# A change to a kernel

A Trainium2 kernel in raw Bass. Each change is traced through the code before it is run; then its result is given, and at the end why.

## The inputs

The reference program's inputs, by name, type and shape:

~~~text
x: float32 [32, 100, 256]
ctx_1024: float32 [32, 361, 256]
L0_xattn_Wq: float32 [256, 256]
L0_xattn_bq: float32 [256]
L0_xattn_Wkv: float32 [256, 512]
L0_xattn_bkv: float32 [512]
L0_ffn_centroids: float32 [8, 256]
L0_ffn_ln_g: float32 [8, 256]
L0_ffn_ln_b: float32 [8, 256]
L0_ffn_w1: float32 [8, 1024, 256]
L0_ffn_b1: float32 [8, 1024]
L0_ffn_w2: float32 [8, 256, 1024]
L0_ffn_b2: float32 [8, 256]
L1_xattn_Wq: float32 [256, 256]
L1_xattn_bq: float32 [256]
L1_xattn_Wk: float32 [256, 256]
L1_xattn_bk: float32 [256]
L1_xattn_Wv: float32 [256, 256]
L1_xattn_bv: float32 [256]
L1_xattn_Wo: float32 [256, 256]
L1_xattn_bo: float32 [256]
L1_xattn_g0: float32 [256]
L1_xattn_b0: float32 [256]
L1_xattn_g1: float32 [256]
L1_xattn_b1: float32 [256]
L1_ffn_Wg: float32 [8, 256]
L1_ffn_W1: float32 [8, 1024, 256]
L1_ffn_b1: float32 [8, 1024]
L1_ffn_Wo: float32 [256, 512]
L1_ffn_bo: float32 [256]
~~~

## The kernel

This version passes the check below. Parts that the changes do not touch are left out, as marked.

~~~python
from contextlib import ExitStack
import concourse.bass as bass
from concourse import mybir
ALU = mybir.AluOpType
ACT = mybir.ActivationFunctionType
F32 = mybir.dt.float32
BF16 = mybir.dt.bfloat16
F32R = mybir.dt.float32r
I32 = mybir.dt.int32
AX_X = mybir.AxisListType.X
NB, LQ, LK, D = 32, 100, 361, 256
DC = D // 128
LKP = LK + LK % 2
# ... lines 14 to 27 left out
KEPT = {"before": [LQ, LQ], "ones": [128, 128], "run": [128, E, NB], "pref": [LQ, E], "tile_no": [128, NTMAX],
        "tok_no": [LQ, 1], "ident": [128, 128]}
class Batch:
    def __init__(self, r, p, low):
        self.r, self.p, self.low = r, p, low
# ... lines 33 to 40 left out
def fixed(b):
    return Batch(b // 2, b % 2, b)
# ... lines 43 to 45 left out
def run_steps(engine, step):
    def peeled(t):
        step(fixed(t + 2).plus(-2), 0 <= t + 1 < NB, t + 2 < NB, 0 <= t < NB, 0 <= t - 1 < NB)
# ... lines 49 to 63 left out
        self.engine, self.sem, self.base, self.n = engine, sem, 0, 0
# ... lines 65 to 72 left out
def attention(nc, layer, t, env):
    H = 16 if layer == 0 else 8
    HD = D // H
    HT = ROWS // HD
    PER = DC * HT
    VW = 32 if layer == 0 else 64
    HG = 128 // VW
    NG = H // HG
    NP = H // 2
# ... lines 82 to 88 left out
    def place(pos):
        r, t = pos // PER, pos % PER
        return slice(ROWS * r, ROWS * r + ROWS), t // HT, t % HT
# ... lines 92 to 94 left out
    POS = {head_at(pos): pos for pos in range(H)}
    sems = []
    with ExitStack() as ctx:
        def sb(name, shape, dt=F32):
            return ctx.enter_context(nc.sbuf_tensor(tag + name, shape, dt))
        def sem(name):
            return stage_semaphore(nc, sems, tag + name)
        wq = sb("wq", [128, DC, D])
        bq = sb("bq", [128, DC])
        bk = sb("bk", [128, DC])
        bvb = sb("bvb", [LQ, D])
        ident = sb("ident", [128, 128])
# ... lines 107 to 112 left out
        ct = [sb(f"ct{p}", [128, DC, LKP]) for p in range(2)]
        ch = [sb(f"ch{p}", [128, DC, LKP], F32R) for p in range(2)]
        cl = [sb(f"cl{p}", [128, DC, LKP], F32R) for p in range(2)]
        wkh, wkl, wvh, wvl = (sb(n, [128, DC, D], F32R) for n in ("wkh", "wkl", "wvh", "wvl"))
# ... lines 117 to 126 left out
        V = [sb(f"V{p}", [128, 3, H, VW]) for p in range(2)]
        mx = sb("mx", [LQ, H], BF16)
        mxr = sb("mxr", [LQ, DC, 128], BF16)
        mxT = sb("mxT", [128, DC, LQ], BF16)
        MXM = sb("MXM", [128, DC, HT, LQ], BF16) if layer == 0 else mxT[:].unsqueeze(2)
        Pr = sb("Pr", [128, 3, H * LQ])
        wk, wv = (Pr[:, k, 0:DC * D].rearrange("p (c d) -> p c d", c=DC) for k in range(2))
        avs = sb("avs", [128, NG, LQ])
        oT = avs
        rs = sb("rs", [LQ, H])
        o = sb("o", [LQ, D])
        st = sb("st", [LQ, 6])
        NL = 2 if layer == 0 else 4
        APPLIED = (0, 1) if layer == 0 else (0, 3)
        mv = [sb(f"mv{k}", [LQ, 2]) for k in range(NL)]
        ve = [sb(f"ve{k}", [LQ, 1]) for k in range(NL)]
        rstd = [sb(f"rstd{k}", [LQ, 2 if layer == 0 and k == 1 else 1]) for k in range(NL)]
        nmr = [sb(f"nmr{k}", [LQ, 1]) for k in range(NL)]
        if layer == 0:
            xp = sb("xp", [LQ, D])
            var2 = sb("var2", [LQ, 1])
            rstd2 = sb("rstd2", [LQ, 1])
        keep = sb("keep", [LQ, D])
        rows = sb("rows", [128, DC, E])
        if layer == 1:
            wo = sb("wo", [128, DC, D])
            g0b, b0b, g1b, b1b, bob = (sb(n, [LQ, D]) for n in ("g0b", "b0b", "g1b", "b1b", "bob"))
            qtok = [sb(f"qtok{p}", [LQ, D]) for p in range(2)]
            o1 = sb("o1", [LQ, D])
            o2 = sb("o2", [LQ, D])
            o3 = sb("o3", [LQ, D])
            yg = [sb(f"yg{p}", [LQ, D]) for p in range(2)]
            gidx = [sb(f"gidx{p}", [LQ, 1], I32) for p in range(2)]
        ST = ctx.enter_context(nc.psum_tensor(tag + "ST", [128, GROUPS, 512], F32))
        SM = ctx.enter_context(nc.psum_tensor(tag + "SM", [128, 2, 512], F32))
# ... lines 162 to 167 stand in the diff
        cl_ready = sem("cl_ready")
        AFF = (RC + DC) * LQ
        loaded = sem("loaded")
        rest_loaded = sem("rest_loaded")
        xp_ready = sem("xp_ready")
        x_loaded = sem("x_loaded")
        x_rest_loaded = sem("x_rest_loaded")
        ct_loaded = [sem(f"ct_loaded{p}") for p in range(2)]
        pads_set = sem("pads_set")
        xh_ready = sem("xh_ready")
        xT_ps = sem("xT_ps")
        xT_sb = sem("xT_sb")
        q_ps = sem("q_ps")
        k_ps = sem("k_ps")
        v_ps = sem("v_ps")
        qf_ready = sem("qf_ready")
        q_hi_ready = sem("q_hi_ready")
        q_lo_ready = sem("q_lo_ready")
        ql_ready = sem("ql_ready")
        kt_ready = sem("kt_ready")
        kl_ready = sem("kl_ready")
        qm_ready = sem("qm_ready")
        k_evac = sem("k_evac")
# ... lines 191 to 205 left out
        var_ready = [sem(f"var_ready{k}") for k in range(NL)]
        rstd_ready = [sem(f"rstd_ready{k}") for k in range(NL)]
        nmr_ready = [sem(f"nmr_ready{k}") for k in range(NL)]
        var2_ready = sem("var2_ready")
        rstd2_ready = sem("rstd2_ready")
        attended_ready = sem("attended_ready")
        x_done = sem("x_done")
        qtok_biased = sem("qtok_biased")
        bias_ready = sem("bias_ready")
        keep_ready = sem("keep_ready")
        keep_stored = sem("keep_stored")
        x_stored = sem("x_stored")
        w1_loaded = sem("w1_loaded")
        dve_own = [sem(f"dve_own{k}") for k in range(3)]
        dve_turns = sem("dve_turns")
        pool_turns = env["pool_turns"]
        o1_ready = sem("o1_ready")
        o3_ready = sem("o3_ready")
        x3_ready = sem("x3_ready")
        oT_ps = sem("oT_ps")
        oT_sb = sem("oT_sb")
        wo_ps = sem("wo_ps")
        wo_used = sem("wo_used")
# ... lines 229 to 235 stand in the diff
        if layer == 0:
            rest += [(env["kept"][n], t[n]) for n in KEPT]
        if layer == 1:
            rest += [(wo, t["wo"])]
            rest += [(w, t[n].partition_broadcast(LQ))
                     for w, n in ((g0b, "g0"), (b0b, "b0"), (g1b, "g1"), (b1b, "b1"), (bob, "bo"))]
        FIRST_LOADED = 16 * len(first)
        REST_LOADED = 16 * len(rest)
        block = ctx.enter_context(nc.Block())
        @block.sync
        def _(sp):
            def load(b):
                if b.low >= 2:
                    sp.wait_ge(cl_ready, b.count(1, -1))
                sp.dma_start(ct[b.p][:], t["ctx"][bass.ds(b.at, 1)].rearrange("o p c k -> p (o c) k")
                             ).then_inc(ct_loaded[b.p], 16)
            def store(b):
                sp.wait_ge(keep_ready, b.count(1, 1))
                sp.dma_start(t["keep"][bass.ds(b.at * LQ, LQ), :], keep[:]).then_inc(keep_stored, 16)
                if layer == 1:
# ... lines 256 to 265 stand in the diff
            for dst, src in rest:
                sp.dma_start(dst[:], src).then_inc(rest_loaded, 16)
            if layer == 0:
                sp.dma_start(X[0:LQ, 4:NB], t["x"][4:NB].rearrange("b q d -> q b d")).then_inc(x_rest_loaded, 16)
            for b in range(2, AHEAD):
                load(fixed(b))
            with sp.Fori(0, E) as i:
                for p in range(2):
                    load(Batch(i, p, p).plus(AHEAD))
                    store(Batch(i, p, p))
                sp.dma_start(env["w1"][:, bass.ds(i, 1)].rearrange("p o c f -> p (o c f)"),
                             t["w1"][:, bass.ds(i, 1)].rearrange("p o c f -> p (o c f)")).then_inc(w1_loaded, 16)
            with sp.Fori(E, (NB - 6) // 2) as i:
                for p in range(2):
                    load(Batch(i, p, p).plus(AHEAD))
                    store(Batch(i, p, p))
            for b in range(NB - 6, NB):
                if b + AHEAD < NB:
                    load(fixed(b + AHEAD))
                store(fixed(b))
            sp.wait_ge(keep_stored, 16 * NB)
            if layer == 1:
                sp.wait_ge(x_stored, 16 * NB)
            sp.wait_ge(w1_loaded, 16 * E)
        @block.tensor
        def _(pe):
# ... lines 292 to 296 left out
            def project_k(b, h):
# ... lines 298 to 301 left out
                summed(M1[:, 0:LKP], [(w(wkh), x(ch)), (w(wkh), x(cl)), (w(wkl), x(ch))]).then_inc(k_ps, 1)
            def project_v(b, kt, M, c0):
# ... lines 304 to 308 left out
                return summed(M[0:n, c0:c0 + D], [(x(ch), w(wvh)), (x(ch), w(wvl)), (x(cl), w(wvh))])
            def first_k(b):
                pe.wait_ge(cl_ready, b.count(1, 1))
                project_k(b, 0)
            def front(b):
# ... lines 314 to 318 left out
                for c in range(DC):
                    last = nc.tensor.transpose(M0[:, c * LQ:(c + 1) * LQ], xh[:, c * 128:(c + 1) * 128],
                                               ident[0:LQ, 0:LQ])
# ... lines 322 to 324 left out
            def project(b):
                pe.wait_ge(xT_sb, b.count(1, 1))
                for h in range(DC):
                    for c in range(DC):
                        last = nc.tensor.matmul(M0[:, h * LQ:(h + 1) * LQ], wq[:, c, h * 128:(h + 1) * 128],
# ... lines 330 to 335 left out
            def project_first(b):
                pe.wait_ge(qf_ready, b.count(1, 1))
                last = project_v(b, 0, M0, 0)
                if layer == 1:
                    for c in range(DC):
                        last = nc.tensor.transpose(M0[0:LQ, D + c * 128:D + (c + 1) * 128], qf[:, c, :], ident[:])
                last.then_inc(v_ps, 1)
            def score_rows(b, j):
# ... lines 344 to 347 left out
                for half in range(2):
                    rows, chunk, m = place(half * NP + j)
                    last = nc.tensor.matmul(SM[0:LQ, half, 0:LKP], QM[b.p][rows, chunk, m, :], KT[b.p][rows, chunk, :],
# ... lines 351 to 379 left out
            def values(b, kt):
                n = KTILES[kt][1]
                pe.wait_ge(exp_done, b.count(NS, kt + 1))
                for g in range(NG):
                    for j in range(HG):
                        h = g * HG + j
                        last = nc.tensor.matmul(M0[VW * j:VW * (j + 1), g * LQ:(g + 1) * LQ],
                                                V[b.p][0:n, kt, h, :], Pr[0:n, kt, POS[h] * LQ:(POS[h] + 1) * LQ],
                                                start=(kt == 0 and g == 0), stop=(kt == 2 and g == NG - 1))
                return last
            def out_transposes(b, out, routed):
                if out:
                    pe.wait_ge(o1_ready, b.count(1, 1))
                    for c in range(DC):
                        last = nc.tensor.transpose(M1[:, c * LQ:(c + 1) * LQ], o1[:, c * 128:(c + 1) * 128],
                                                   ident[0:LQ, 0:LQ])
                if routed:
                    src = keep if layer else xp
                    pe.wait_ge(xp_ready if layer == 0 else keep_ready, b.count(1, 1 - LAG))
                    for c in range(DC):
                        last = nc.tensor.transpose(M1[:, (RC + c) * LQ:(RC + c + 1) * LQ],
                                                   src[:, c * 128:(c + 1) * 128], ident[0:LQ, 0:LQ])
# ... lines 402 to 420 left out
            def start_k(nxt, nxt2, prev, tail):
# ... lines 422 to 424 left out
                first_k(nxt2)
            def step(b, fr, ahead, back, tail):
                nxt, nxt2, prev = b.plus(1), b.plus(2), b.plus(-1)
                def rows_of(*pairs):
# ... lines 429 to 439 left out
                rows_of(*((0,), ())[layer])
# ... lines 441 to 443 left out
                rows_of(*((1,), (0,))[layer])
                if back:
                    scores(b, 1)
                rows_of(*((2,), (1,))[layer])
                if back:
                    free_m0(nxt, fr)
                    values(b, 0)
                rows_of(*((3,), ())[layer])
                if back:
                    scores(b, 2)
                rows_of(*((4,), (2,))[layer])
                if tail:
                    if fr:
                        pe.wait_ge(v_evac, nxt.count(2, 1))
                    out_transposes(prev, layer == 1, prev.low >= LAG)
                if back:
                    values(b, 1)
                rows_of(*((5,), ())[layer])
                if tail:
                    out_product(prev, layer == 1, prev.low >= LAG)
                if back:
                    values(b, 2).then_inc(av_ps, 1)
                rows_of(*((6,), (3,))[layer])
                if ahead:
                    start_k(nxt, nxt2, prev, tail)
                rows_of(*((7,), ())[layer])
                if back:
                    pe.wait_ge(avs_copied, b.count(1, 1))
# ... lines 472 to 479 stand in the diff
            if layer == 1:
                for b in (NB, NB + 1):
                    pe.wait_ge(wo_used, b)
                    out_transposes(fixed(b), False, True)
                    out_product(fixed(b), False, True)
        @block.scalar
        def _(act):
            def copy_k(b, h):
                act.wait_ge(kl_ready, b.count(1))
                act.wait_ge(k_ps, b.count(2, h + 1))
                nc.scalar.activation(KF[:, h, :], M1[:, 0:LKP], ACT.Identity, bias=bk[:, h:h + 1]
                                     ).then_inc(k_evac, 1)
            def split_k(b):
                act.wait_ge(k_evac, b.count(2, 2))
                if b.low >= 2:
                    act.wait_ge(st_ps, b.count(NS, -NS))
                nc.scalar.activation(KT[b.p][:], KF[:], ACT.Copy).then_inc(kt_ready, 1)
                act.wait_ge(qf_ready, b.count(1, 1))
                if layer == 0:
                    nc.scalar.activation(q_hi[:], qf[:], ACT.Copy).then_inc(q_hi_ready, 1)
                else:
                    nc.scalar.activation(QM[b.p][:, :, 0, :], qf[:], ACT.Copy).then_inc(qm_ready, 1)
            def high_context(b):
                act.wait_ge(ct_loaded[b.p], b.r * 16 + 16)
                if b.low >= 2:
                    act.wait_ge(v_ps, b.count(2, -2))
                nc.scalar.activation(ch[b.p][:], ct[b.p][:], ACT.Copy).then_inc(ch_ready, 1)
            def copy_v(b, kt, M, c0):
                n = KTILES[kt][1]
                return nc.scalar.activation(V[b.p][0:n, kt, :, 0:HD],
                                            M[0:n, c0:c0 + D].rearrange("p (h d) -> p h d", h=H), ACT.Copy)
# ... lines 511 to 538 left out
            def projected(b):
# ... lines 540 to 542 left out
                for h in range(DC):
                    last = nc.scalar.activation(qf[:, h, :], M0[:, h * LQ:(h + 1) * LQ], ACT.Identity,
                                                bias=bq[:, h:h + 1])
# ... lines 546 to 572 left out
            def step(b, fr, ahead, back, tail):
                if fr:
                    front(b.plus(1))
                if ahead:
                    high_context(b.plus(2))
# ... lines 578 to 585 left out
                for s in range(NS):
                    if back:
                        n = KTILES[s][1]
                        act.wait_ge(st_ps, b.count(NS, s + 1))
                        nc.scalar.activation(Pr[0:n, s, :].rearrange("p (r q) -> p r q", r=GROUPS),
                                             ST[0:n, :, 0:PER * LQ], ACT.Exp, scale=SCALE).then_inc(exp_done, 1)
                    if fr and s == 0:
                        values_out(b.plus(1))
                    if tail and layer == 0 and s == 1:
                        attended_rows(b.plus(-1))
                    if tail and s == 2:
                        prev = b.plus(-1)
                        copy_out(prev, 0, RC + DC if prev.low >= LAG else DC)
                    if tail and layer == 0 and s == 2:
                        kept(b.plus(-1))
                    if ahead and s == 2:
                        input_rows(b.plus(2))
                if back:
                    act.wait_ge(av_ps, b.count(1, 1))
                    act.wait_ge(avt_ps, b.count(1))
                    nc.scalar.activation(avs[:], M0[:, 0:NG * LQ].rearrange("p (g q) -> p g q", g=NG), ACT.Copy
                                         ).then_inc(avs_copied, 1)
                if ahead:
# ... lines 609 to 619 stand in the diff
            run_steps(act, step)
            if layer == 1:
                copy_out(fixed(NB), DC, 2 * DC)
                kept(fixed(NB - 1))
                copy_out(fixed(NB + 1), DC, 2 * DC)
        @block.gpsimd
        def _(pool):
            def wait_apart():
                pool.sem_inc(pool_turns, 1)
            def power(k, b):
                pool.wait_ge(var_ready[k], b.count(1, 1))
                if k in APPLIED:
                    pool.wait_ge(xh_ready if k == 0 else keep_ready, b.count(1))
                n = rstd[k].shape[1]
                nc.gpsimd.tensor_tensor(rstd[k][:], ve[k][:].to_broadcast([LQ, n]), powers[:, 0:n], ALU.pow
                                        ).then_inc(rstd_ready[k], 1)
                if k in APPLIED:
                    pool.wait_ge(rstd_ready[k], b.count(1, 1))
                    wait_apart()
                    if layer == 0 and k == 1:
                        nc.gpsimd.tensor_scalar(var2[:], mv[k][:, 1:2], rstd[k][:, 1:2], LN_EPS, ALU.mult, ALU.add
                                                ).then_inc(var2_ready, 1)
                    nc.gpsimd.tensor_scalar(nmr[k][:], mv[k][:, 0:1], rstd[k][:, 0:1], -1.0, ALU.mult, ALU.mult
# ... lines 643 to 682 left out
            def low_parts(b):
# ... lines 684 to 686 left out
                nc.gpsimd.tensor_tensor(KL[b.p][:], KF[:], KT[b.p][:], ALU.subtract).then_inc(kl_ready, 1)
                if layer == 0:
# ... lines 689 to 691 left out
                    nc.gpsimd.tensor_tensor(qf[:], qf[:], q_hi[:], ALU.subtract).then_inc(q_lo_ready, 1)
            def low_context(b):
                pool.wait_ge(ch_ready, b.count(1, 1))
                if b.low >= 2:
                    pool.wait_ge(v_ps, b.count(2, -2))
                nc.gpsimd.tensor_tensor(cl[b.p][:], ct[b.p][:], ch[b.p][:], ALU.subtract).then_inc(cl_ready, 1)
            def masked_low(b):
                if b.low >= 1:
                    pool.wait_ge(st_ps, b.count(NS))
                if layer == 1:
                    pool.wait_ge(qm_ready, b.count(1, 1))
                    nc.gpsimd.tensor_tensor(QL[:, :, 0, :], qf[:], QM[b.p][:, :, 0, :], ALU.subtract
# ... lines 704 to 706 left out
                nc.gpsimd.tensor_tensor(
                    QL[:], qf[:].unsqueeze(2).to_broadcast([128, DC, HT, LQ]),
                    mask[:].unsqueeze(1).unsqueeze(3).to_broadcast([128, DC, HT, LQ]), ALU.mult).then_inc(ql_ready, 1)
            def masked_max(b):
# ... lines 711 to 713 left out
                nc.gpsimd.tensor_tensor(
                    MXM[:], mxT[:].unsqueeze(2).to_broadcast([128, DC, HT, LQ]),
                    mask_bf[:].unsqueeze(1).unsqueeze(3).to_broadcast([128, DC, HT, LQ]), ALU.mult).then_inc(mxm_ready, 1)
# ... lines 717 to 720 left out
            def step(b, fr, ahead, back, tail):
# ... lines 722 to 735 left out
                if ahead and layer == 1:
                    if tail:
                        pool.wait_ge(o1_ready, prev.count(1, 1))
                    low_context(nxt2)
# ... lines 740 to 742 left out
                    power(0, nxt2)
                if ahead and layer == 0:
                    low_context(nxt2)
                if tail and layer == 0:
                    attended_twice(prev)
                if ahead and layer == 1 and nxt2.low + 1 < NB:
                    gather_rows(nxt2.plus(1))
                if fr:
                    masked_low(nxt)
                if ends:
                    power(3, prev2)
                if fr and layer == 0:
                    value_bias(nxt)
                if fr and layer == 1:
                    query_bias(nxt)
                if ahead and layer == 1 and nxt2.low + 1 < NB:
                    gather(nxt2.plus(1))
                if back and layer == 1:
                    queries_added(b)
            if layer == 1:
                for b in range(2):
                    gather_rows(fixed(b))
                    gather(fixed(b))
# ... lines 766 to 773 stand in the diff
                nc.gpsimd.memset(V[p][:, :, :, HD:HD + 1], 1.0)
            if layer == 0:
                nc.gpsimd.tensor_copy(mask_bf[:], mask[:])
# ... lines 777 to 783 stand in the diff
                power(2, fixed(NB - 1))
                residual1(fixed(NB - 1))
                power(3, fixed(NB - 1))
        @block.vector
        def _(dve):
            V_ = nc.vector
            link = Links(dve, dve_own[0])
            def wait_apart():
                dve.sem_inc(dve_turns, 1)
            def norm_stats(k, b, src):
                moments(src)
                variance(k, b)
            def moments(src):
                wait_apart()
                link.counted(V_.bn_stats(st[:], src))
            def variance(k, b):
                link.settled()
                if k in APPLIED:
                    dve.wait_ge(nmr_ready[k], b.count(1))
                wait_apart()
                link(V_.bn_aggr(mv[k][:], st[:]))
                V_.tensor_scalar(ve[k][:], mv[k][:, 1:2], LN_EPS, None, ALU.add).then_inc(var_ready[k], 1)
            def rstd_of(k, b):
# ... lines 807 to 809 left out
            def input_stats(b):
                if layer == 1:
                    dve.wait_ge(yg_loaded[b.p], b.r * 16 + 16)
                    V_.scalar_tensor_tensor(xrow(b), yg[b.p][:], env["alpha"][:, bass.ds(b.at, 1)], xrow(b),
                                            ALU.mult, ALU.add).then_inc(x2_done, 1)
                    dve.wait_ge(x2_done, b.count(1, 1))
                norm_stats(0, b, xrow(b))
            def masked_queries(b):
# ... lines 818 to 820 left out
                V_.tensor_tensor(
                    QM[b.p][:], qf[:].unsqueeze(2).to_broadcast([128, DC, HT, LQ]),
                    mask[:].unsqueeze(1).unsqueeze(3).to_broadcast([128, DC, HT, LQ]), ALU.mult).then_inc(qm_ready, 1)
            def maxima(b, j):
# ... lines 825 to 827 left out
                pair = mx[:].rearrange("q (half j) -> q half j", half=2)[:, :, j]
                V_.tensor_reduce(pair, SM[0:LQ, :, 0:LK], AX_X, ALU.max
                                 ).then_inc(max_done, 1)
            def repeat_max(b):
                dve.wait_ge(max_done, b.count(NP, NP))
                dve.wait_ge(mxT_ps, b.count(1))
                for c in range(DC):
                    heads = mx[:].rearrange("q (r c m) -> q c r m", r=GROUPS, c=DC)[:, c]
                    out = mxr[:, c, :].rearrange("q (r m d) -> q r m d", r=GROUPS, d=HD)
                    last = V_.tensor_copy(out, heads.unsqueeze(3).to_broadcast([LQ, GROUPS, HT, HD]))
                last.then_inc(mxr_ready, 1)
            def normalise(b):
# ... lines 840 to 842 left out
                mm = ST[0:LQ, 0, :].rearrange("q (h w) -> q h w", h=H)
                link(V_.reciprocal(rs[:], mm[:, :, HD]))
                V_.tensor_tensor(o[:].rearrange("q (h d) -> q h d", h=H), mm[:, :, 0:HD],
                                 rs[:].unsqueeze(2).to_broadcast([LQ, H, HD]), ALU.mult).then_inc(norm_read, 1)
# ... lines 847 to 857 left out
            def scaled(out, k, src, gain):
                return V_.scalar_tensor_tensor(out, src, mv[k][:, 0:1], gain, ALU.subtract, ALU.mult)
            def shifted(out, k, shift):
                return V_.scalar_tensor_tensor(out, out, rstd[k][:], shift, ALU.mult, ALU.add)
# ... lines 862 to 911 left out
            def step1(b, fr, ahead, back, tail):
                nxt, nxt2, prev, prev2 = b.plus(1), b.plus(2), b.plus(-1), b.plus(-2)
                ends = tail and prev2.low >= 0
                if tail:
                    residual(prev)
                    residual_stats(prev)
                for j in range(NP):
                    if fr:
                        maxima(nxt, j)
                    if tail and j == 0:
                        tail1a(prev)
                        tail1c(prev)
                    if ends and j == 2:
                        end1(prev2, 0)
                    if ahead and j == 2:
                        input_stats(nxt2)
                    if tail and j == 2:
                        take_product(prev, True, prev.low >= 2)
                    if ends and j == 2:
                        end1(prev2, 1)
                if fr:
                    repeat_max(nxt)
                if back:
                    normalise(b)
# ... lines 936 to 944 stand in the diff
            input_stats(fixed(0))
            run_dve(dve, step, link, dve_own, OWN_PER_ROUND[layer])
            if layer == 1:
                end1(fixed(NB - 1), 0)
                end1(fixed(NB - 1), 1)
                take_product(fixed(NB), False, True)
                take_product(fixed(NB + 1), False, True)
    end_stage(nc, sems)
def run_dve(dve, step, link, own, per):
    def peeled(t):
        step(fixed(t + 2).plus(-2), 0 <= t + 1 < NB, t + 2 < NB, 0 <= t < NB, 0 <= t - 1 < NB)
    for t in range(-1, LOOP_FROM):
        peeled(t)
    with dve.Fori(LOOP_FROM // 2, LOOP_TO // 2) as i:
        link.sem, link.base, link.n = own[1], (i - LOOP_FROM // 2) * per, 0
        for p in range(2):
            step(Batch(i, p, LOOP_FROM + p), True, True, True, True)
        assert link.n == per, link.n
    link.sem, link.base, link.n = own[2], 0, 0
    for t in range(LOOP_TO, NB + 1):
        peeled(t)
OWN_PER_ROUND = (10, 24)
def routing(nc, layer, t, env):
    NT = (NT0, NT1)[layer]
# ... lines 969 to 971 left out
    with ExitStack() as ctx:
        def sb(name, shape, dt=F32):
            return ctx.enter_context(nc.sbuf_tensor(tag + name, shape, dt))
        def sem(name):
            return stage_semaphore(nc, sems, tag + name)
        before, ones, run, pref, tile_no, tok_no, ident = (env["kept"][n] for n in KEPT)
# ... lines 978 to 995 left out
        tile_b = sb("tile_b", [LQ, NB], BF16)
        row_b = sb("row_b", [LQ, NB], BF16)
        seqs = sb("seqs", [LQ, 2, NB], BF16)
        in_row = [sb("in_row0", [LQ, 128, NB], BF16)]
        in_tile = [sb("in_tile0", [LQ, 3, NT, NB], BF16)]
        if layer == 0:
            rows_of = sb("rows_of", [LQ, 128, NB], BF16)
            tiles_of = sb("tiles_of", [LQ, NT, NB], BF16)
        else:
            spare = env["high"][0:LQ, EARLY:E].rearrange("q e c f -> q (e c f)").bitcast(BF16)
            ends = [0, 128 * NB, 128 * NB + NT * NB, 2 * 128 * NB + NT * NB, 2 * 128 * NB + 4 * NT * NB]
            rows_of, tiles_of, row1, tile1 = (spare[:, a:z] for a, z in zip(ends, ends[1:]))
            rows_of, row1 = (v.rearrange("q (r b) -> q r b", b=NB) for v in (rows_of, row1))
            tiles_of = tiles_of.rearrange("q (j b) -> q j b", b=NB)
            in_row.append(row1)
            in_tile.append(tile1.rearrange("q (a j b) -> q a j b", a=3, b=NB))
# ... lines 1012 to 1018 left out
        loaded = sem("loaded")
# ... lines 1020 to 1029 left out
        slots_ready = sem("slots_ready")
        listed = sem("listed")
        high_ready = sem("high_ready")
        consts = [(rows_of, t["rows_of"]), (tiles_of, t["tiles_of"][:, 0:NT]), (seqs, t["seqs"])]
# ... lines 1034 to 1036 left out
        def _(sp):
            for dst, src in consts:
                sp.dma_start(dst[:], src).then_inc(loaded, 16)
# ... lines 1040 to 1042 left out
                sp.wait_ge(by_seq_ready, 1)
                sp.dma_start(t["lists"].rearrange("k b q -> b k q"), by_seq[:]).then_inc(by_seq_stored, 16)
                sp.wait_ge(by_seq_stored, 16)
                sp.dma_start(env["flat"][:], t["lists"].rearrange("k b q -> k (b q)").rearrange(
                    "k (p i) -> p k i", i=FLAT)).then_inc(flat_loaded, 16)
                sp.wait_ge(flat_loaded, 16)
        @block.scalar
        def _(act):
            act.wait_ge(act_ready, 1)
            if layer == 0:
                nc.scalar.activation(env["alpha"][:], top[:], ACT.Sigmoid).then_inc(act_done, 1)
            else:
                nc.scalar.activation(pr[:], w[:], ACT.Exp).then_inc(act_done, 1)
                for e in range(EARLY):
                    nc.scalar.activation(env["high"][:, e], env["w1"][:, e], ACT.Copy).then_inc(high_ready, 1)
                act.wait_ge(flat_ps, 1)
                nc.scalar.activation(by_seq[:].rearrange("b k q -> b (k q)"), PS[0:NB, 3, 0:4 * LQ], ACT.Copy
                                     ).then_inc(by_seq_ready, 1)
        @block.tensor
        def _(pe):
            pe.wait_ge(mask_ready, 1)
            nc.tensor.matmul(PS[0:LQ, 0, 0:BE], before[:], MM[:].rearrange("q b e -> q (b e)"),
                             start=True, stop=True)
# ... lines 1066 to 1072 stand in the diff
                        last = nc.tensor.transpose(PS[0:NB, 3, a * LQ:(a + 1) * LQ], by_token[:, a, :],
# ... lines 1074 to 1079 stand in the diff
            last.then_inc(listed, 1)
        @block.vector
        def _(dve):
            V_ = nc.vector
            link = Links(dve, own)
            def over_e(x):
                return x[:].unsqueeze(2).to_broadcast([x.shape[0], x.shape[1], E])
            def over_b(x, n):
                return x[0:n, :].unsqueeze(1).to_broadcast([n, NB, E])
            def tiles_and_experts():
                link(V_.tensor_tensor(cmp2[:], tile_no[:].unsqueeze(2).to_broadcast([128, NTMAX, E]),
                                      tend[:].unsqueeze(1).to_broadcast([128, NTMAX, E]), ALU.is_ge))
                link(V_.tensor_reduce(fl[:], cmp2[:], AX_X, ALU.add))
                link(V_.tensor_scalar(fl[:], fl[:], float(E - 1), None, ALU.min))
                link(V_.tensor_copy(env["tile_e"][:], fl[:]))
            def first_max(k, src):
                link(V_.tensor_reduce(top[:], src, AX_X, ALU.max))
                link(V_.tensor_tensor(w[:], src, over_e(top), ALU.is_equal))
                link(V_.tensor_tensor(w[:], w[:], over_b(pref, LQ), ALU.mult))
                link(V_.tensor_reduce(den[:], w[:], AX_X, ALU.max))
                link(V_.tensor_tensor(M[k][:], w[:], over_e(den), ALU.is_equal))
            if layer == 0:
                first_max(0, AFF[:])
                V_.tensor_copy(top[:], top[:]).then_inc(act_ready, 1)
                V_.tensor_copy(MM[:], M[0][:]).then_inc(mask_ready, 1)
            else:
                link(V_.tensor_reduce(top[:], AFF[:], AX_X, ALU.max))
                V_.tensor_tensor(w[:], AFF[:], over_e(top), ALU.subtract).then_inc(act_ready, 1)
# ... lines 1108 to 1110 left out
                link(V_.tensor_tensor(pr[:], pr[:], over_e(den), ALU.mult))
                first_max(0, pr[:])
                link(V_.tensor_copy(val[0][:], top[:]))
                link(V_.scalar_tensor_tensor(pr[:], M[0][:], -2.0, pr[:], ALU.mult, ALU.add))
# ... lines 1115 to 1121 left out
                for k in range(2):
                    V_.tensor_tensor(by_token[:, 2 + k, :], val[k][:], den[:], ALU.mult).then_inc(flat_ready, 1)
                dve.wait_ge(flat_ready, 2)
            dve.wait_ge(counted, 1)
            link(V_.tensor_copy(tot[:].rearrange("p e b -> p b e"), PS[:, 1, 0:BE].rearrange("p (b e) -> p b e", e=E)))
            link(V_.tensor_tensor_scan(upto[:].rearrange("p e b -> p (e b)"), run[:].rearrange("p e b -> p (e b)"),
                                       tot[:].rearrange("p e b -> p (e b)"), 0.0, ALU.mult, ALU.add))
            link(V_.tensor_scalar(count[:], upto[:, :, NB - 1], 127.0, None, ALU.add))
            link(V_.tensor_scalar(ntile[:], count[:], 7, None, ALU.logical_shift_right))
            link(V_.tensor_tensor_scan(tend[:], ones[:, 0:E], ntile[:], 0.0, ALU.mult, ALU.add))
            link(V_.tensor_tensor(tbase[:], tend[:], ntile[:], ALU.subtract))
            link(V_.tensor_scalar(tbase[:], tbase[:], 128.0, None, ALU.mult))
            link(V_.tensor_tensor(upto[:], upto[:], tot[:], ALU.subtract))
            link(V_.tensor_tensor(pos[:], PS[0:LQ, 0, 0:BE].rearrange("q (b e) -> q b e", e=E),
                                  upto[0:LQ].rearrange("q e b -> q b e"), ALU.add))
            link(V_.tensor_tensor(pos[:], pos[:], over_b(tbase, LQ), ALU.add))
            for k in range(layer + 1):
                link(V_.tensor_tensor(w[:], pos[:], M[k][:], ALU.mult))
                link(V_.tensor_reduce(den[:], w[:], AX_X, ALU.add))
                link(V_.tensor_copy(env["slots"][k][:], den[:]))
                if layer == 1:
                    V_.tensor_copy(by_token[:, k, :], den[:]).then_inc(flat_ready, 1)
                    dve.wait_ge(flat_ready, 3 + k)
                link(V_.tensor_scalar(tile_i[:], env["slots"][k][:], 7, None, ALU.logical_shift_right))
                link(V_.tensor_scalar(row_i[:], env["slots"][k][:], 127, None, ALU.bitwise_and))
                link(V_.tensor_copy(tile_b[:], tile_i[:]))
# ... lines 1148 to 1162 stand in the diff
                    dve.wait_ge(high_ready, e + 1)
                    V_.tensor_tensor(env["low"][:, e], env["w1"][:, e], env["high"][:, e], ALU.subtract
                                     ).then_inc(env["split"], 1)
                dve.wait_ge(high_ready, EARLY)
            dve.wait_ge(listed, 1)
            link(V_.tensor_copy(seq_f[:], PS[:, 2, 0:NT]))
            if layer == 1:
                link(V_.tensor_scalar(second[:], seq_f[:], float(NB), None, ALU.is_ge))
                link(V_.scalar_tensor_tensor(seq_f[:], second[:], float(-NB), seq_f[:], ALU.mult, ALU.add))
            link(V_.tensor_copy(tok_f[:], PS[:, 2, NT:2 * NT]))
            link(V_.scalar_tensor_tensor(tok_f[:], seq_f[:], float(LQ), tok_f[:], ALU.mult, ALU.add))
            link(V_.tensor_copy(env["toks"][:, 0:NT], tok_f[:]))
            if layer == 0:
                dve.wait_ge(act_done, 1)
    end_stage(nc, sems)
def expert_tiles(nc, t, env):
    NT = NT0
    G = FC
    SECOND = 16 * len(env["second"])
    tag = "e0_"
    sems = []
    with ExitStack() as ctx:
        def sb(name, shape, dt=F32):
            return ctx.enter_context(nc.sbuf_tensor(tag + name, shape, dt))
        def sem(name):
            return stage_semaphore(nc, sems, tag + name)
        w1 = env["w1"]
        ident = sb("ident", [128, 128])
# ... lines 1191 to 1219 left out
        small = [(ident, t["ident"]), (lng, t["lng"]), (lnb, t["lnb"]), (b1, t["b1"]),
# ... lines 1221 to 1237 left out
        def _(pool):
            def gather(j, first):
                if not first:
# ... lines 1241 to 1253 left out
        def _(pe):
            def rows(j, first):
                pe.wait_ge(rows_loaded, j * 16 + 16)
                if not first:
                    pe.wait_ge(xT_ready, j)
                for c in range(DC):
                    last = nc.tensor.transpose(PX[:, c * 128:(c + 1) * 128], xs[:, c * 128:(c + 1) * 128], ident[:])
                last.then_inc(x_ps, 1)
            def up(j, first):
                e = expert_of(pe, j)
                pe.wait_ge(xT_ready, j + 1)
                if not first:
# ... lines 1266 to 1271 left out
            def turn(j, first):
                pe.wait_ge(h_ready, j + 1)
                if not first:
                    pe.wait_ge(hT_act, j)
                    pe.wait_ge(hT_dve, j)
                for g in range(G):
                    last = nc.tensor.transpose(PT[:, g // 4, g % 4, :], hs[:, g * 128:(g + 1) * 128], ident[:])
                last.then_inc(hT_ps, 1)
            def down(j, first):
# ... lines 1281 to 1283 left out
                if not first:
# ... lines 1285 to 1309 left out
        def _(act):
            def tile(j, first):
                act.wait_ge(h_ps, j + 1)
                if not first:
# ... lines 1314 to 1318 left out
                if not first:
# ... lines 1320 to 1329 left out
        def _(dve):
            V_ = nc.vector
            def columns(j, first):
                e = expert_of(dve, j)
                dve.wait_ge(x_ps, j + 1)
                if not first:
                    dve.wait_ge(h_ps, j)
                for c in range(DC):
                    a = V_.tensor_scalar(xT[:, c, :], PX[:, c * 128:(c + 1) * 128],
                                         lng[:, bass.ds(e * DC + c, 1)], lnb[:, bass.ds(e * DC + c, 1)],
                                         ALU.mult, ALU.add)
                a.then_inc(xT_ready, 1)
            def hidden(j, first):
                e = expert_of(dve, j)
                dve.wait_ge(hT_ps, j + 1)
                if not first:
# ... lines 1346 to 1378 left out
def gated_tiles(nc, t, env):
    NT = NT1
# ... lines 1381 to 1386 left out
    with ExitStack() as ctx:
        def sb(name, shape, dt=F32):
            return ctx.enter_context(nc.sbuf_tensor(tag + name, shape, dt))
        def sem(name):
            return stage_semaphore(nc, sems, tag + name)
        w1, high, low, b1, ident = env["w1"], env["high"], env["low"], env["second_buf"], env["kept"]["ident"]
# ... lines 1393 to 1476 left out
        def _(pool):
            def gather(j, p, first):
                if not first:
# ... lines 1480 to 1506 left out
        def _(pe):
            def rows(j, p, r, first):
                pe.wait_ge(rows_loaded[p], r * 16 + 16)
                if not first:
                    pe.wait_ge(xT_ready, j)
                for c in range(DC):
                    last = nc.tensor.transpose(PX[:, c * 128:(c + 1) * 128], xs[p][:, c * 128:(c + 1) * 128], ident[:])
# ... lines 1514 to 1542 left out
            def turn(b, p, low):
# ... lines 1544 to 1546 left out
                for g in range(G):
                    last = nc.tensor.transpose(PT[:, g * 128:(g + 1) * 128], comb[p][:, g * 128:(g + 1) * 128], ident[:])
# ... lines 1549 to 1567 left out
        def _(act):
            def sigmoid(j, first):
                act.wait_ge(sig_in, j + 1)
                if not first:
                    act.wait_ge(h_ready, j)
                nc.scalar.activation(sg[:], ab[:, GH:F], ACT.Sigmoid).then_inc(sig_done, 1)
            def high_columns(j, p, first):
                act.wait_ge(x_ps, j + 1)
                if not first:
# ... lines 1577 to 1619 left out
        def _(dve):
            V_ = nc.vector
            def columns(j, p, first):
                dve.wait_ge(xT_high, j + 1)
                if not first:
                    dve.wait_ge(h_ps, j - 1)
                V_.tensor_tensor(xTl[p][:].rearrange("p c q -> p (c q)"), PX[:, 0:D],
                                 xTh[p][:].rearrange("p c q -> p (c q)"), ALU.subtract).then_inc(xT_ready, 1)
            def split(e):
                if e >= EARLY:
                    dve.wait_ge(high_ready, e + 1 - EARLY)
                V_.tensor_tensor(low[:, e], w1[:, e], high[:, e], ALU.subtract).then_inc(env["split"], 1)
            def biased(j, p, first):
# ... lines 1633 to 1635 left out
                if not first:
# ... lines 1637 to 1639 left out
            def gated(j, p, r, first):
                dve.wait_ge(h_read, j + 1)
                dve.wait_ge(sig_done, j + 1)
                if not first:
                    dve.wait_ge(g_stored[p], r * 16)
                V_.tensor_tensor(hs[p][:], ab[:, 0:GH], sg[:], ALU.mult).then_inc(h_ready, 1)
            def shifted(b, p, r):
                dve.wait_ge(xr_loaded[p], r * 16 + 16)
                dve.sem_inc(dve_turns, 1)
                V_.scalar_tensor_tensor(xr[p][:], b2[:], ssum[:, bass.ds(b, 1)], xr[p][:], ALU.mult, ALU.add
# ... lines 1650 to 1673 left out
            def combine(b, p, r, far):
# ... lines 1675 to 1678 left out
                V_.scalar_tensor_tensor(comb[p % 2][:], GR[p][:, 0, :], share0[:, bass.ds(b, 1)], GR[p][:, 1, :],
                                        ALU.mult, ALU.add).then_inc(comb_ready, 1)
# ... lines 1681 to 1702 left out
def program(nc, t):
# ... lines 1704 to 1708 left out
    with ExitStack() as ctx:
# ... lines 1710 to 1724 left out
        consts = {n: t[n] for n in (*KEPT, "rows_of", "tiles_of", "seqs")}
        for layer in range(2):
# ... lines 1727 to 1733 left out
            with ExitStack() as inner:
# ... lines 1735 to 1737 left out
                else:
                    second = X[:].rearrange("p b d -> p (b d)").rearrange("p (e f) -> p e f", e=E)
                    env["second"] = [(second, mine["b1"].partition_broadcast(128))]
                    env["high"] = inner.enter_context(nc.sbuf_tensor("w1_high", [128, E, DC, F], F32R))
                    env["low"] = nc.alloc_sbuf_tensor_at("w1_low", [128, E, DC, F], F32R, offset=env["w1_at"])
                    env["split"] = inner.enter_context(nc.semaphore("w1_split"))
                env["second_buf"] = second
                env["second_loaded"] = inner.enter_context(nc.semaphore(f"second_loaded{layer}"))
# ... lines 1746 to 1752 left out
def constants():
# ... lines 1754 to 1757 left out
    half = mybir.dt.np(BF16)
    each = np.ones((LQ, 1, NB), half)
    return {
        "ident": np.eye(128, dtype=np.float32),
# ... lines 1762 to 1766 left out
        "rows_of": np.arange(128).astype(half)[None, :, None] * each,
        "tiles_of": np.arange(NTMAX).astype(half)[None, :, None] * each,
        "seqs": np.arange(2 * NB).astype(half).reshape(1, 2, NB) * np.ones((LQ, 1, 1), half),
        "tok_no": q[:, None].astype(np.float32),
# ... lines 1771 to 1814 left out
~~~

## The check

Each version is built for the chip and then run in the instruction-level simulator with its race detector on. The run must end, and the outputs must be finite and agree with the reference within bounds. A version can fail by a data race, a semaphore race, a deadlock, NaN or inf, wrong values, a read of memory that it has not written, or a refusal by the build. The simulator fills memory that was never written with NaN and refuses most reads of bytes that still belong to an earlier tile. The race detector takes semaphore waits and drains, with what follows from them, as order. Queue order serves between TensorE's matmuls and transposes, except in the row-tile case below; on another engine it does not order a compute instruction's write after an earlier compute instruction's read, whatever the distance. It also counts as data races, when nothing orders them, two engines on one PSUM bank and 32-partition quadrant, reads included; two matmuls from different row tiles of one tiling mode into one bank and quadrant; and two Pool instructions in which different Q7 cores both read or both write the same 16 partitions, the cores being counted from each operand's start partition. A wait on an engine's compute instruction covers its earlier compute instructions. Most reads of SBUF or PSUM bytes last written under another tensor's name are refused, padding included.

## Change 1, to the kernel above

~~~diff
--- before.py
+++ after.py
@@ -162,6 +162,8 @@
         M0 = ctx.enter_context(nc.psum_tensor(tag + "M0", [128, 512], F32))
         M1 = ctx.enter_context(nc.psum_tensor(tag + "M1", [128, 512], F32))
         wk_loaded = sem("wk_loaded")
+        wv_loaded = sem("wv_loaded")
+        first_low = sem("first_low")
         w_high = sem("w_high")
         w_split = sem("w_split")
         ch_ready = sem("ch_ready")
@@ -229,7 +231,7 @@
         yg_loaded = [sem(f"yg_loaded{p}") for p in range(2)]
         x2_done = sem("x2_done")
         gidx_ready = sem("gidx_ready")
-        first = [(bq, t["bq"]), (bk, t["bk"]), (ident, t["ident"]), (wq, t["wq"]), (wv, t["wv"])]
+        first = [(bq, t["bq"]), (bk, t["bk"]), (ident, t["ident"]), (wq, t["wq"])]
         if layer == 0:
             first += [(mask, t["mask"])]
         rest = [(bvb, t["bv"].partition_broadcast(LQ)), (rows, t["rows"])]
@@ -256,10 +258,11 @@
                     sp.wait_ge(x3_ready, b.count(1, 1))
                     sp.dma_start(t["x_rows"][bass.ds(b.at * LQ, LQ), :],
                                  X[0:LQ, bass.ds(b.at, 1), :].rearrange("q o d -> q (o d)")).then_inc(x_stored, 16)
+            sp.dma_start(wk, t["wk"]).then_inc(wk_loaded, 16)
+            load(fixed(0))
+            sp.dma_start(wv, t["wv"]).then_inc(wv_loaded, 16)
             if layer == 0:
                 sp.dma_start(X[0:LQ, 0:4], t["x"][0:4].rearrange("b q d -> q b d")).then_inc(x_loaded, 16)
-            sp.dma_start(wk, t["wk"]).then_inc(wk_loaded, 16)
-            load(fixed(0))
             for dst, src in first:
                 sp.dma_start(dst[:], src).then_inc(loaded, 16)
             load(fixed(1))
@@ -472,8 +475,10 @@
                     for g in range(NG):
                         last = nc.tensor.transpose(ST[0:LQ, 0, g * 128:(g + 1) * 128], avs[:, g, :], ident[:])
                     last.then_inc(avt_ps, 1)
+            pe.wait_ge(w_split, 1)
+            pe.wait_ge(first_low, 1)
+            first_k(fixed(0))
             pe.wait_ge(w_split, 2)
-            first_k(fixed(0))
             pe.wait_ge(loaded, FIRST_LOADED)
             pe.wait_ge(pads_set, 4)
             run_steps(pe, step)
@@ -609,11 +614,12 @@
                     copy_k(b.plus(2), 0)
                 if layer == 1 and tail and b.plus(-2).low >= 0:
                     kept(b.plus(-2))
-            act.wait_ge(loaded, FIRST_LOADED)
             act.wait_ge(wk_loaded, 16)
             nc.scalar.activation(wkh[:], wk, ACT.Copy).then_inc(w_high, 1)
+            high_context(fixed(0))
+            act.wait_ge(wv_loaded, 16)
             nc.scalar.activation(wvh[:], wv, ACT.Copy).then_inc(w_high, 1)
-            high_context(fixed(0))
+            act.wait_ge(loaded, FIRST_LOADED)
             act.wait_ge(pads_set, 4)
             copy_k(fixed(0), 0)
             input_rows(fixed(0))
@@ -766,8 +772,10 @@
             nc.gpsimd.memset(powers[:, 0:1], -0.5)
             nc.gpsimd.memset(powers[:, 1:2], -1.0)
             nc.gpsimd.memset(ones_bf[:], 1.0).then_inc(pads_set, 1)
-            for p in range(2):
-                nc.gpsimd.memset(V[p][:], 0.0).then_inc(pads_set, 1)
+            nc.gpsimd.memset(V[0][:], 0.0).then_inc(pads_set, 1)
+            pool.wait_ge(ch_ready, 1)
+            nc.gpsimd.tensor_tensor(cl[0][:, 1], ct[0][:, 1], ch[0][:, 1], ALU.subtract).then_inc(cl_ready, 1)
+            nc.gpsimd.memset(V[1][:], 0.0).then_inc(pads_set, 1)
             pool.wait_ge(loaded, FIRST_LOADED)
             pool.wait_ge(pads_set, 3)
             for p in range(2):
@@ -777,7 +785,6 @@
             nc.gpsimd.tensor_scalar(neg_ident[:], ident[0:LQ, 0:LQ], -1.0 / HD, 0.0, ALU.mult, ALU.add
                                     ).then_inc(pads_set, 1)
             pool.wait_ge(pads_set, 4)
-            low_context(fixed(0))
             power(0, fixed(0))
             run_steps(pool, step)
             if layer == 1:
@@ -936,9 +943,12 @@
                 if tail:
                     tail1b(prev)
             step = (step0, step1)[layer]
+            dve.wait_ge(w_high, 1)
+            V_.tensor_tensor(wkl[:], wk, wkh[:], ALU.subtract).then_inc(w_split, 1)
+            dve.wait_ge(ch_ready, 1)
+            V_.tensor_tensor(cl[0][:, 0], ct[0][:, 0], ch[0][:, 0], ALU.subtract).then_inc(first_low, 1)
             dve.wait_ge(loaded, FIRST_LOADED)
             dve.wait_ge(w_high, 2)
-            V_.tensor_tensor(wkl[:], wk, wkh[:], ALU.subtract).then_inc(w_split, 1)
             V_.tensor_tensor(wvl[:], wv, wvh[:], ALU.subtract).then_inc(w_split, 1)
             if layer == 0:
                 dve.wait_ge(x_loaded, 16)
@@ -1066,7 +1076,7 @@
             nc.tensor.matmul(PS[:, 1, 0:BE], ones[0:LQ, :], MM[:].rearrange("q b e -> q (b e)"),
                              start=True, stop=True).then_inc(counted, 1)
             for k in range(layer + 1):
-                pe.wait_ge(slots_ready, k + 1)
+                pe.wait_ge(slots_ready, 2 * k + 1)
                 if k == 1:
                     pe.wait_ge(flat_ready, 4)
                     for a in range(4):
@@ -1074,6 +1084,8 @@
                                                    ident[0:LQ, 0:LQ])
                     last.then_inc(flat_ps, 1)
                 for b in range(NB):
+                    if b == NB // 2:
+                        pe.wait_ge(slots_ready, 2 * k + 2)
                     last = nc.tensor.matmul(PS[:, 2, 0:2 * NT], in_row[k][:, :, b],
                                             in_tile[k][:, 0:2, :, b].rearrange("q a j -> q (a j)"),
                                             start=(k == 0 and b == 0), stop=(k == layer and b == NB - 1))
@@ -1148,15 +1160,18 @@
                 link(V_.tensor_copy(row_b[:], row_i[:]))
                 if k == 0:
                     dve.wait_ge(loaded, 16 * len(consts))
-                link(V_.tensor_tensor(in_row[k][:], rows_of[:],
-                                      row_b[:].unsqueeze(1).to_broadcast([LQ, 128, NB]), ALU.is_equal))
-                link(V_.tensor_tensor(in_tile[k][:, 2], tiles_of[:],
-                                      tile_b[:].unsqueeze(1).to_broadcast([LQ, NT, NB]), ALU.is_equal))
-                V_.tensor_tensor(in_tile[k][:, 0], in_tile[k][:, 2],
-                                 seqs[:, k, :].unsqueeze(1).to_broadcast([LQ, NT, NB]), ALU.mult)
-                V_.tensor_scalar(in_tile[k][:, 1], in_tile[k][:, 2], tok_no[:], None, ALU.mult
-                                 ).then_inc(slots_ready, 1)
-                dve.wait_ge(slots_ready, k + 1)
+                for half in range(2):
+                    H = NB // 2
+                    bs = slice(half * H, half * H + H)
+                    link(V_.tensor_tensor(in_row[k][:, :, bs], rows_of[:, :, bs],
+                                          row_b[:, bs].unsqueeze(1).to_broadcast([LQ, 128, H]), ALU.is_equal))
+                    link(V_.tensor_tensor(in_tile[k][:, 2, :, bs], tiles_of[:, :, bs],
+                                          tile_b[:, bs].unsqueeze(1).to_broadcast([LQ, NT, H]), ALU.is_equal))
+                    V_.tensor_tensor(in_tile[k][:, 0, :, bs], in_tile[k][:, 2, :, bs],
+                                     seqs[:, k, bs].unsqueeze(1).to_broadcast([LQ, NT, H]), ALU.mult)
+                    V_.tensor_scalar(in_tile[k][:, 1, :, bs], in_tile[k][:, 2, :, bs], tok_no[:], None, ALU.mult
+                                     ).then_inc(slots_ready, 1)
+                dve.wait_ge(slots_ready, 2 * k + 2)
             tiles_and_experts()
             if layer == 1:
                 for e in range(LISTED):
~~~

### Trace

1. The hunks in order.
 - Semaphores: `wv_loaded` and `first_low` are new.
 - `first`: loses `(wv, t["wv"])`, so `FIRST_LOADED` falls by 16.
 - SP: order becomes wk, `load(fixed(0))`, wv, X, `first`, `load(fixed(1))`.
 - PE: `first_k(fixed(0))` now follows `w_split` 1 and `first_low` 1, and `w_split` 2 comes after it.
 - ACT: wkh, `high_context(fixed(0))`, `wv_loaded`, wvh, then `loaded`.
 - Pool: memset V[0], wait `ch_ready` 1, subtract chunk 1 into `cl[0]` with `cl_ready`, memset V[1]; `low_context(fixed(0))` is dropped.
 - DVE: wkl early, then chunk 0 of `cl[0]` with `first_low`, then `loaded`, `w_high` 2, wvl.
 - Routing PE and DVE: `slots_ready` goes from one to two increments per k, and `in_row`/`in_tile` are built in halves of NB/2 = 16 columns.

2. Who loads wk and wv before their readers? wk and wv are `Pr[:, k, 0:DC * D]`, k = 0 and 1, which are disjoint slices. ACT waits `wk_loaded` 16 before reading wk, and `wv_loaded` 16 before reading wv. DVE reads wk after `w_high` 1, which ACT's wkh copy gives after that wait. It reads wv after `w_high` 2. Each load has its own semaphore, so neither can be met by another DMA's partial increments. These reads are ordered.

3. Could the start hang? SP issues wk, ct[0] and wv with no wait, since `load` waits only when `b.low >= 2`. ACT reaches `ch_ready` after `wk_loaded` and `ct_loaded[0]` 16. Pool's new `pool.wait_ge(ch_ready, 1)` therefore needs only ACT and SP. DVE's `w_high` 1 and `ch_ready` 1 need the same two. PE then gets `w_split` 1, `first_low` 1 and `cl_ready` 1. Pool continues to the third `pads_set` and on to 4. ACT's `pads_set` 4 comes after `high_context`, so no cycle forms in the printed lines.

4. Does the first K projection see complete operands? It uses wkh, wkl, ch[0] and cl[0]. `w_split` 1 is wkl; it was taken after wkh, so wkh is covered. `first_low` covers chunk 0 of cl[0], after `ch_ready`. `first_k` itself does `pe.wait_ge(cl_ready, b.count(1, 1))`, which for b = 0 is 1, and that is now Pool's chunk 1. Both chunks are therefore ordered before PE. Projection of V comes later, after `w_split` 2, so wvl and wvh are ordered too. The writers of the two chunks touch different bytes of `cl[0]`.

5. What did `cl_ready` signal elsewhere? Before, it meant that the whole of ct[0] had been read by Pool. Its other printed waiter is SP:
 `if b.low >= 2: sp.wait_ge(cl_ready, b.count(1, -1))`
 followed by `sp.dma_start(ct[b.p][:], ...)`. Given that `b.count(1, 1)` is used for "batch b done" with one increment per batch, `b.count(1, -1)` for b = 2 is 1. `fixed(2)` has p = 0, so this DMA rewrites all of `ct[0]`, both chunks. The question is whether the DVE's read of `ct[0][:, 0]` is ordered before it.

6. The new readers of ct[0] are three: ACT (high_context), Pool (chunk 1) and DVE (chunk 0, `V_.tensor_tensor(cl[0][:, 0], ct[0][:, 0], ch[0][:, 0], ...).then_inc(first_low, 1)`). Pool's increment of `cl_ready` follows its wait on `ch_ready`, so ACT's read is carried. Nothing in Pool's printed path waits on `first_low`, or on any DVE increment made after the chunk 0 read, before that increment. `first_low` is waited on in one printed place only, by PE. SP does not wait on PE either.

7. Are there other SP waits before `load` of batch 2? The printed SP order is wk, load 0, wv, X (layer 0), `first`, load 1, `rest`, the X remainder (layer 0), then `for b in range(2, AHEAD): load(fixed(b))`. No `wait_ge` stands among them. AHEAD's value is left out. If it is above 2, batch 2 loads here; if it is 2, the first trip of the Fori does `load(Batch(i, p, p).plus(AHEAD))`, which is batch 2, before `store` of batch 0 and its `keep_ready` wait. Either way `cl_ready` 1 is the only gate.

8. So the DVE read of ct[0] chunk 0 and the DMA write of ct[0] for batch 2 have no order. By hand: `ch_ready` becomes 1, Pool and DVE both start. DVE must first have finished wkl. Pool may finish chunk 1 and raise `cl_ready` while DVE is still reading chunk 0; SP then issues the DMA into those bytes. The semaphores permit this, and between these two the detector takes only waits and drains, with what follows from them, as order, so a late DMA in time does not help. For b = 3, `cl_ready` 2 comes from `low_context(fixed(1))`, which reads all of ct[1] on Pool. The fault is confined to batch 2.

9. The remaining reuse of cl[0] and ch[0]: `low_context` and `high_context` of batch 2 wait `v_ps` `b.count(2, -2)`. PE's V projections come after its `first_low` wait, so those writes are ordered after DVE.

10. Routing. For k = 0 PE waits `slots_ready` 1, runs b = 0..15, waits 2 at b = 16, and runs 16..31. For k = 1 the values are 3 and 4. DVE increments on the last `tensor_scalar` of each half, after the linked writes and the `in_tile[k][:, 0]` multiply, and a wait on it covers those. The second half writes columns 16..31 while PE reads 0..15, different bytes. The closing `dve.wait_ge(slots_ready, 2 * k + 2)` gives 2 and 4, which match. The `H` there shadows no printed name in `routing`. The half slices are ordinary strided operands with at most three dims. No fault is seen here.

11. Weighing: the one fault found is step 8, an unordered read of `ct[0][:, 0]` on the Vector engine against the batch 2 context DMA, present in both layers on every schedule as the detector counts order, first in layer 0. Nothing printed fails at the build or hangs earlier. The forecast is a data race.

Verdict before the run: it fails with a data race (chance of passing: 5 in 100).

### Result

The version failed with a data race.

~~~text
RaceCondition: Single-core race (core 0)
WRITE(a0_ct0) without proper synchronization with prior op READ(a0_ct0) which is DVE instruction #2, but this WRITE is only synchronized with DVE instructions through #0. The current op is SDMA packets on HWDGE queue of SP (qSPDynamicHW) engines 0,1,2,3,4,5,6,7,8,9,10,11,12,13,14,15 (#20 on engine 0).
Prior Instruction I-3716 : DVE TensorTensor wait:S[a0_ch_ready]>=1 out=[dt.float32r@a0_cl0_set:[[724, 128], [1, 362]]] in=[dt.float32@a0_ct0_set:[[724, 128], [1, 362]], dt.float32r@a0_ch0_set:[[724, 128], [1, 362]]] op=AluOpType.subtract  update:S[a0_first_low]++1
Current Instruction I-73 :  SP DMACopy wait:S[a0_cl_ready]>=1 out=[dt.float32@a0_ct0_set:[[724, 128], [1, 724]]] in=[dt.float32@in_ctx_set+185344:[[724, 128], [1, 724]]] queue=qSPDynamicHW mode=Copy oob_is_err=True cce_op=AluOpType.bypass single_packet=False ant_dge_precooked=True  update:S[a0_ct_loaded0]+=16
~~~

## Trying a fix

Step 8 found this fault. I-3716 is the DVE read of `ct[0][:, 0]` that raises `first_low`; I-73 is batch 2's SP load, gated only by `cl_ready` >= 1 from Pool. SP must also wait for `first_low` before that load.

~~~diff
--- before.py
+++ after.py
@@ -271,4 +271,5 @@
             if layer == 0:
                 sp.dma_start(X[0:LQ, 4:NB], t["x"][4:NB].rearrange("b q d -> q b d")).then_inc(x_rest_loaded, 16)
+            sp.wait_ge(first_low, 1)
             for b in range(2, AHEAD):
                 load(fixed(b))
~~~

The wait stands before every load of batch 2, whatever `AHEAD` is, and so orders the DVE read before the DMA. `first_low` is raised once and needs only `w_high` 1 and `ch_ready` 1, which rest on loads SP has already issued, so no cycle forms. Batch 3 follows Pool's full read of `ct[1]`. The remaining risk is a second fault, perhaps in the routing halves, that this early race hid. Chance of passing: 90 in 100.

The patched version passed the check.

The pass confirms that `sp.wait_ge(first_low, 1)` closes the race in the simulator; the patched version was not run on a chip. It cures the fault and keeps the split. The wait stands directly before the loop whose first load would be batch 2, and before the first round of the `Fori` if that loop is empty. It gives up only the overlap of that load with the DVE read. The routing halves passed too, but no run tested them alone.

## Why change 1 failed

The rule that decides the case: a buffer may be overwritten only when every engine's earlier read of it is ordered before the overwrite; here that order must come from semaphore waits, directly or through another engine's waits. It comes from the check's statement that the detector takes semaphore waits and drains as order; the Trainium skill's architecture page says that engines run in parallel and synchronize only through semaphores.

Before the change `low_context(fixed(0))` on Pool read both chunks, so its increment covered the whole read. On hardware the values could be wrong if the DMA wrote those bytes before the DVE read had finished.

The trace in hindsight. Steps 5 to 8 decided it, and they hold: the changed meaning of `cl_ready`, and `first_low` waited on by PE alone. AHEAD's value is left out, and step 7 treats both cases. The pass of the patched version bears out, in the simulator, the trace's checks on the start order, the operands of `first_k` and the routing halves.

To carry over. When one engine's read of a buffer is split across two engines, check every wait that guards the buffer's next overwrite: an increment from one half says nothing of the other half's read unless it is itself ordered after that read.
